# A change to a kernel

A Trainium2 kernel in raw Bass. Each change is traced through the code before it is run; then its result is given, and at the end why.

## The inputs

From the reference program:

~~~python
kernel_name = 'mk_conv_preact_d1_conv_nchw512_e91004'
_drawn_inputs = setup_inputs
def setup_inputs(seed: int = 0):
    np.random.seed(seed)
    _w = jnp.asarray
    def _rec_inputs():
        import jax
        import jax.numpy as jnp
        _gk = jax.random.key(seed)
        x = -7.109e-05 + 0.9999 * jax.random.normal(jax.random.fold_in(_gk, 1), (2, 512, 256, 256), jnp.float32)
        return x
    x = _rec_inputs()
    def _L0_conv_setup():
        import jax, jax.numpy as jnp
        import numpy as np
        B, C, H, W = (2, 512, 256, 256)
        EPS = 1e-05
        def _dwconv(x, k):
            return jax.lax.conv_general_dilated(x, k, window_strides=(1, 1), padding='VALID', dimension_numbers=('NCHW', 'OIHW', 'NCHW'), feature_group_count=x.shape[1])
        def _bn_relu(y, gamma, beta):
            m = jnp.mean(y, axis=(0, 2, 3), keepdims=True)
            v = jnp.var(y, axis=(0, 2, 3), keepdims=True)
            yn = (y - m) * jax.lax.rsqrt(v + EPS)
            return jax.nn.relu(yn * gamma.reshape(1, -1, 1, 1) + beta.reshape(1, -1, 1, 1))
        key = jax.random.key(seed)
        ks = jax.random.split(key, 11)
        inp = {'x': jax.random.normal(ks[0], (B, C, H, W), dtype=jnp.float32), 'w1': jax.random.normal(ks[1], (C, 1, H, 1), dtype=jnp.float32) * 0.05, 'w2': jax.random.normal(ks[2], (C, 1, 1, W), dtype=jnp.float32) * 0.05, 'g1': jax.random.uniform(ks[3], (C,), dtype=jnp.float32) + 0.5, 'b1': jax.random.normal(ks[4], (C,), dtype=jnp.float32) * 0.1, 'g2': jax.random.uniform(ks[5], (C,), dtype=jnp.float32) + 0.5, 'b2': jax.random.normal(ks[6], (C,), dtype=jnp.float32) * 0.1, 'lw1': jax.random.normal(ks[7], (2 * C, C), dtype=jnp.float32) * 0.02, 'lb1': jax.random.normal(ks[8], (2 * C,), dtype=jnp.float32) * 0.02, 'lw2': jax.random.normal(ks[9], (C, 2 * C), dtype=jnp.float32) * 0.02, 'lb2': jax.random.normal(ks[10], (C,), dtype=jnp.float32) * 0.02}
        return inp
    _L0_conv_all = _L0_conv_setup()
    _L0_conv_in = {k: v for k, v in _L0_conv_all.items() if k in ('w1', 'w2', 'g1', 'b1', 'g2', 'b2', 'lw1', 'lb1', 'lw2', 'lb2', )}
    del _L0_conv_all
    return {
        "x": x,
        "L0_conv_w1": _L0_conv_in["w1"],
        "L0_conv_w2": _L0_conv_in["w2"],
        "L0_conv_g1": _L0_conv_in["g1"],
        "L0_conv_b1": _L0_conv_in["b1"],
        "L0_conv_g2": _L0_conv_in["g2"],
        "L0_conv_b2": _L0_conv_in["b2"],
        "L0_conv_lw1": _L0_conv_in["lw1"],
        "L0_conv_lb1": _L0_conv_in["lb1"],
        "L0_conv_lw2": _L0_conv_in["lw2"],
        "L0_conv_lb2": _L0_conv_in["lb2"],
    }
def setup_inputs(seed=0):
    import zlib
    import numpy as np
    out = dict(_drawn_inputs(seed))
    spreads = {}
    factors = {'L0_conv_w1': 3.719,
     'L0_conv_w2': 181.262,
     'L0_conv_g1': 8.0,
     'L0_conv_b1': 17.115,
     'L0_conv_b2': 8.0,
     'L0_conv_lb1': 200.0,
     'L0_conv_lb2': 200.0,
     'L0_conv_g2': 8.0}
    for name, (base, spread) in spreads.items():
        noise = np.random.default_rng([zlib.crc32(name.encode()), seed]).standard_normal(out[name].shape)
        drawn = base * np.exp(spread * noise) if base else spread * noise
        out[name] = jnp.asarray(drawn.astype(out[name].dtype))
    for name, factor in factors.items():
        out[name] = (out[name] * factor).astype(out[name].dtype)
    return out
~~~

## The kernel

This version passes the check below. Parts that the changes do not touch are left out, as marked.

~~~python
import concourse.bass as bass
from concourse import mybir
from contextlib import ExitStack
P = 128
B, C, H, W = 2, 512, 256, 256
G = 32
CG = C // G
E = P // CG
JR = H // E
JH = JR // 2
UNITS = 2 * G
S = 9
HALF = JH * W
QG = 4
Q = G // QG
GB = P // CG
HID = 2 * C
HT = HID // P
CT = C // P
GROUP_N = CG * H * W
BN_N = B * W
EPS = 1e-5
POOL_ROWS = 3
DVE_ROWS = JH - POOL_ROWS
SET = 4
SETS = 4
LEFT = 32
FIRST = UNITS // 2
FG = G // 2
FQ = Q // 2
RING3 = 19
KEPT = 4
HELD = 5
REWORK = FIRST - KEPT
AHEAD = 3
LAST_ORDER = list(range(UNITS - HELD, UNITS)) + list(range(UNITS - HELD))
def slot_of(u, b):
    if u < RING3:
        return u % 3 + 4 * b
    if u < FIRST:
        return u % 4 + 4 * b
    if b == 0:
        return u % 4
    return 8 if u == UNITS - HELD else 4 + u % 2 + 2 * (u >= UNITS - 2)
def rework_slot(r):
    return (8, 6, 7)[r % AHEAD]
def last_slot(i):
    return (8 + i) % S if i < 1 or i % S == 0 else (3 + i % S) % 8
LOADS = [[] for _ in range(S)]
STORES = [[] for _ in range(S)]
for _u in range(FIRST):
    for _b in range(B):
        LOADS[slot_of(_u, _b)].append(("x", _u, _b))
for _u in range(FIRST, UNITS):
    for _b in range(B):
        LOADS[slot_of(_u, _b)].append(("x", _u, _b))
for _r in range(REWORK):
    LOADS[rework_slot(_r)].insert(len(LOADS[rework_slot(_r)]) - 1, ("re", _r))
    STORES[rework_slot(_r)].append(("re", _r))
for _u in range(FIRST - KEPT, UNITS):
    STORES[slot_of(_u, 0)].append(("x", _u, 0))
for _i in range(UNITS):
    if _i >= HELD:
        LOADS[last_slot(_i)].append(("last", _i))
    STORES[last_slot(_i)].append(("last", _i))
def landed(slot, key):
    return 16 * (LOADS[slot].index(key) + 1)
def written(slot, key):
    return 16 * (STORES[slot].index(key) + 1)
def conv_preact(nc, x, w1, w2, g1, b1, g2, b2, w2_rows, lw1, lb1, lw2, lb2, out):
    f32 = mybir.dt.float32
    bf16 = mybir.dt.bfloat16
    ALU = mybir.AluOpType
    ACT = mybir.ActivationFunctionType
    AX = mybir.AxisListType
    x_v = x.rearrange("b (g c) (e j) w -> g (c e) b (j w)", c=CG, e=E)
    out_v = out.rearrange("b (g c) (e j) w -> g (c e) b (j w)", c=CG, e=E)
    with ExitStack() as ctx:
        def sb(name, shape, dt=f32):
            return ctx.enter_context(nc.sbuf_tensor(name, shape, dt))
        def pb(name):
            return ctx.enter_context(nc.psum_tensor(name, [P, 512], f32))
        def sem(name):
            return ctx.enter_context(nc.semaphore(name))
# ... lines 85 to 88 left out
        w1_sb = sb("w1_sb", [P, G, JR])
        w2_c = sb("w2_c", [P, CT, W])
        w2_copy = sb("w2_copy", [P, 2, W])
        spread = sb("spread", [P, GB, P])
        prod = sb("prod", [P, B, POOL_ROWS, W])
        tree = sb("tree", [P, 2, B, POOL_ROWS, LEFT])
        mul_junk = sb("mul_junk", [P, 2, SET, W], mybir.dt.float8e5)
        sq_junk = sb("sq_junk", [P, HALF], mybir.dt.float8e5)
        mixed = sb("mixed", [P, CT, C])
        z = sb("z", [P, 2, B * W])
        w2_sb = z[:].rearrange("p i n -> p (i n)").rearrange("p (g j) -> p g j", g=G)
        prob = z[0:1, 0, :]
        own = sb("own", [P, CG])
        own2 = sb("own2", [P, 2, 2 * CG])
        fold4 = sb("fold4", [P, 32])
        sel = sb("sel", [P, 2, E, 2 * CG])
        ident = sb("ident", [P, P])
        sum_rows = sb("sum_rows", [P, 2, QG, CG])
        row_mask = sb("row_mask", [P, 2])
        share = sb("share", [P, 1])
        one = sb("one", [1, 1])
        minus_half = sb("minus_half", [P, QG * B + B])
        eps = sb("eps", [P, 2])
        y2s = sb("y2s", [P, 2 * QG, B, JR])
        affine_in = sb("affine_in", [P, 4, G])
        affine = sb("affine", [P, 2, 2, Q])
        lb1_sb = sb("lb1_sb", [P, HT])
        bias = sb("bias", [1, C])
        tap_part = sb("tap_part", [P, 2, G])
        tap_sum = sb("tap_sum", [P, 2, 2, Q // 2])
        y_part = sb("y_part", [P, 2, B * W])
        y_sum = sb("y_sum", [P, G, B])
        sq_sum = sb("sq_sum", [P, 2, G, B])
        nmean, var = sb("nmean", [P, QG * B + B]), sb("var", [P, QG * B + B])
        rstd_a = sb("rstd_a", [P, FQ, QG * B + B])
        nmr_a = sb("nmr_a", [P, FQ, QG * B + B])
        rstd_b = sb("rstd_b", [P, FG, 2 * B])
        nmr_b = sb("nmr_b", [P, FG, 2 * B])
        off = sb("off", [P, 2, B])
        bn_st = sb("bn_st", [P, 2, 6])
        bn_mv = sb("bn_mv", [P, 2, 2])
        bn_var = sb("bn_var", [P, 2])
        bn_rstd = sb("bn_rstd", [P, 2])
        bn_a = sb("bn_a", [P, 2])
        bn_m = sb("bn_m", [P, 2])
        bn_b = sb("bn_b", [P, 2])
        dots = sb("dots", [P, Q, B])
        neg_max = sb("neg_max", [1, 1])
        exp_sum = sb("exp_sum", [1, 1])
        prob_c = sb("prob_c", [P, CT])
        prob_g = sb("prob_g", [P, G])
        scale = sb("scale", [P, B, G])
        shift = sb("shift", [P, B, G])
        ps_w2 = [pb("ps_w2_0"), pb("ps_w2_1")]
        ps_part = [pb("ps_part0"), pb("ps_part1")]
        ps_y1 = pb("ps_y1")
        ps_y2 = pb("ps_y2")
        ps_m = pb("ps_m")
        ps_l = pb("ps_l")
        x_loaded = [sem(f"x_loaded{s}") for s in range(S)]
        x_stored = [sem(f"x_stored{s}") for s in range(S)]
        w1_loaded, w2_loaded, w2c_loaded, small_loaded = (
# ... lines 151 to 174 left out
        var_ready, rstd_ready = sem("var_ready"), sem("rstd_ready")
# ... lines 176 to 178 left out
        exp_asked, exp_done = sem("exp_asked"), sem("exp_done")
        prob_ready, prob_turned, prob_copied, prob_spread, prob_taken = (
            sem(n) for n in ("prob_ready", "prob_turned", "prob_copied", "prob_spread", "prob_taken"))
# ... lines 182 to 184 left out
        block = ctx.enter_context(nc.Block())
        def bc(ap, n):
            return ap.unsqueeze(len(ap.shape)).to_broadcast(list(ap.shape) + [n])
        def stage(q, n):
            return 16 * q + n
        def batch_of(g):
            return g // QG if g < FG else FQ + g - FG
        def quad_of_batch(k):
            if k < FQ:
                return k
            g = FG + k - FQ
            if g == G - 1:
                return Q - 1
            return g // QG - 1 if g % QG == 0 and g > FG else None
        def part_of(u):
            return slice((u % 2) * HALF, (u % 2 + 1) * HALF)
        @block.sync
        def _(sp):
            def free_of_statistics(u, b):
                sp.wait_ge(rows_done, SETS * (2 * u + b + 1))
                sp.wait_ge(squared, 2 * u + b + 1)
                if u < FIRST:
                    sp.wait_ge(multiplied, 2 * u + b + 1)
                sp.wait_ge(pe_read_x, u + 1)
            def load(u, b):
                s = slot_of(u, b)
                n = LOADS[s].index(("x", u, b))
                if n == 0 and s in (3, 7):
                    sp.wait_ge(mixed_copied, CT)
                    sp.wait_ge(bias_copied, 1)
                elif n:
                    before = LOADS[s][n - 1]
                    if before in STORES[s]:
                        sp.wait_ge(x_stored[s], written(s, before))
                    else:
                        free_of_statistics(before[1], before[2])
                sp.dma_start(xs[:, s, :], x_v[u // 2, :, b, part_of(u)]).then_inc(x_loaded[s], 16)
            def load_again(r):
                s = rework_slot(r)
                if r >= AHEAD:
                    sp.wait_ge(x_stored[s], written(s, ("re", r - AHEAD)))
                elif r:
                    free_of_statistics(FIRST - 3 + r, 1)
                sp.dma_start(xs[:, s, :], x_v[r // 2, :, 0, part_of(r)]).then_inc(x_loaded[s], 16)
# ... lines 229 to 235 left out
            for i, v in enumerate((g1, b1, g2, b2)):
                sp.dma_start(affine_in[:, i], v.unsqueeze(0).to_broadcast([GB, CG, G])).then_inc(small_loaded, 16)
            sp.dma_start(lb1_sb[:], lb1).then_inc(small_loaded, 16)
            sp.dma_start(bias[:], lb2).then_inc(small_loaded, 16)
# ... lines 240 to 243 left out
            sp.dma_start(lw2_sb, lw2.rearrange("(o p) c -> p o c", p=P)).then_inc(lw2_loaded, 16)
            for u in range(3, FIRST):
                for b in range(B):
                    load(u, b)
            load_again(0)
            load(FIRST, 1)
            load(FIRST + 1, 1)
            load_again(1)
            load_again(2)
            for i in range(0, KEPT, 2):
                u = FIRST - KEPT + i
                sp.wait_ge(scaled_first, i // 2 + 1)
                sp.dma_start(out_v[u // 2, :, 0, part_of(u)], xs[:, slot_of(u, 0), :]
                             ).then_inc(x_stored[slot_of(u, 0)], 16)
            for u in range(FIRST, UNITS):
                load(u, 0)
                if u >= FIRST + 2:
                    load(u, 1)
                if u - FIRST + AHEAD < REWORK:
                    load_again(u - FIRST + AHEAD)
            for i in range(HELD, UNITS):
                s, u = last_slot(i), LAST_ORDER[i]
                if i < S:
                    sp.wait_ge(x_stored[s], written(s, ("x", UNITS - S + i, 0)))
                else:
                    sp.wait_ge(x_stored[s], written(s, ("last", i - S)))
                sp.dma_start(xs[:, s, :], x_v[u // 2, :, 1, part_of(u)]).then_inc(x_loaded[s], 16)
            for s in range(S):
                sp.wait_ge(x_stored[s], 16 * len(STORES[s]))
        @block.gpsimd
        def _(pool):
            n = [0]
            def then_wait(ins):
                n[0] += 1
                ins.then_inc(pool_step, 1)
                pool.wait_ge(pool_step, n[0])
            def select(t, pattern, base, mult, op, fill):
                return nc.gpsimd.affine_select(out=t, in_=t, compare_op=op, fill=fill, base=base,
                                               pattern=pattern, channel_multiplier=mult)
            then_wait(nc.gpsimd.memset(spread[:], 0.0))
            then_wait(select(spread[:].rearrange("p g (c e) -> p g c e", e=E),
                             [[-CG, GB], [-1, CG], [0, E]], 0, 1, ALU.not_equal, 1.0))
            pool.sem_inc(masks_built, 1)
            then_wait(nc.gpsimd.memset(own[:], 1.0))
            then_wait(select(own[:], [[-E, CG]], 0, 1, ALU.is_ge, 0.0))
            then_wait(select(own[:], [[E, CG]], E - 1, -1, ALU.is_ge, 0.0))
            def build(g):
                qp = g // QG % 2
                if g % QG < 2:
                    nc.gpsimd.tensor_copy(taps[:, g % 2, :, CG * (1 - qp):CG * (2 - qp)],
                                          own[:].unsqueeze(1).to_broadcast([P, JR, CG]))
                nc.gpsimd.tensor_tensor(
                    taps[:, g % 2, :, CG * qp:CG * (qp + 1)], own[:].unsqueeze(1).to_broadcast([P, JR, CG]),
                    bc(w1_sb[:, g, :], CG), ALU.mult).then_inc(taps_ready, 1)
            pool.wait_ge(w1_loaded, 16)
            build(0)
            build(1)
            then_wait(nc.gpsimd.memset(own2[:], 0.0))
            then_wait(nc.gpsimd.tensor_copy(own2[:, 0, 0:CG], own[:]))
            then_wait(nc.gpsimd.tensor_copy(own2[:, 1, CG:2 * CG], own[:]))
            then_wait(nc.gpsimd.memset(ident[:], 0.0))
            then_wait(select(ident[:], [[-1, P]], 0, 1, ALU.not_equal, 1.0))
            then_wait(nc.gpsimd.memset(sum_rows[:], 0.0))
            then_wait(select(sum_rows[:], [[CG, 2], [-32, QG], [-1, CG]], -CG, 1, ALU.not_equal, 1.0 / GROUP_N))
            then_wait(nc.gpsimd.memset(share[:], 1.0 / GROUP_N))
            then_wait(nc.gpsimd.memset(one[:], 1.0))
            then_wait(nc.gpsimd.memset(fold4[:], 0.0))
            for a in range(4):
                then_wait(select(fold4[:], [[-1, 32]], -32 * a, 1, ALU.not_equal, 1.0))
            pool.sem_inc(masks_built, 1)
            def tree_unit(u):
                g = u // 2
                for b in range(B):
                    s = slot_of(u, b)
                    pool.wait_ge(x_loaded[s], landed(s, ("x", u, b)))
                    if b == 0:
                        pool.wait_ge(w2_copied, g + 1)
                        if u:
                            pool.wait_ge(tree_done, 2 * u)
                    nc.gpsimd.tensor_tensor(
                        prod[:, b], xs[:, s, DVE_ROWS * W:].rearrange("p (r w) -> p r w", w=W),
                        w2_copy[:, g % 2].unsqueeze(1).to_broadcast([P, POOL_ROWS, W]), ALU.mult
                    ).then_inc(multiplied, 1)
                for b in range(B):
                    pool.wait_ge(multiplied, 2 * u + b + 1)
                    nc.gpsimd.tensor_tensor(prod[:, b, :, 0:128], prod[:, b, :, 0:128], prod[:, b, :, 128:256],
                                            ALU.add).then_inc(added, 1)
                for b in range(B):
                    pool.wait_ge(added, 4 * u + b + 1)
                    nc.gpsimd.tensor_tensor(prod[:, b, :, 0:64], prod[:, b, :, 0:64], prod[:, b, :, 64:128],
                                            ALU.add).then_inc(added, 1)
                if u >= 2:
                    pool.wait_ge(y2_done, u - 1)
                for b in range(B):
                    pool.wait_ge(added, 4 * u + 2 + b + 1)
                    nc.gpsimd.tensor_tensor(tree[:, u % 2, b], prod[:, b, :, 0:32], prod[:, b, :, 32:64],
                                            ALU.add).then_inc(tree_done, 1)
            def group_factors(k):
                q = quad_of_batch(k)
                if k < FQ:
                    r, m, width = rstd_a[:, k], nmr_a[:, k], QG * B + B
                else:
                    r, m, width = rstd_b[:, k - FQ], nmr_b[:, k - FQ], (B if q is None else 2 * B)
                pool.wait_ge(var_ready, k + 1)
                then_wait(nc.gpsimd.tensor_tensor(r[:, 0:width], var[:, 0:width], minus_half[:, 0:width], ALU.pow))
                last = nc.gpsimd.tensor_tensor(m[:, 0:width], nmean[:, 0:width], r[:, 0:width], ALU.mult)
                last.then_inc(rstd_ready, 1)
                if q is not None:
                    pool.wait_ge(rstd_ready, k + 1)
                    if q:
                        pool.wait_ge(z_done, 4 * q)
                    nc.gpsimd.tensor_tensor(
                        off[:], m[:, width - B:width].unsqueeze(1).to_broadcast([P, 2, B]),
                        bc(tap_sum[:, q % 2, :, q // 2], B), ALU.mult).then_inc(off_ready, 1)
            def channel_factors(q):
                pool.wait_ge(bn_ready, q + 1)
                then_wait(nc.gpsimd.tensor_tensor(bn_var[:], bn_mv[:, :, 1], eps[:], ALU.add))
                then_wait(nc.gpsimd.tensor_tensor(bn_rstd[:], bn_var[:], minus_half[:, 0:2], ALU.pow))
                if q:
                    pool.wait_ge(relu_done, 2 * q)
                then_wait(nc.gpsimd.tensor_tensor(bn_a[:], bn_rstd[:], affine[:, :, 0, q], ALU.mult))
                then_wait(nc.gpsimd.tensor_tensor(bn_m[:], bn_mv[:, :, 0], bn_a[:], ALU.mult))
                nc.gpsimd.tensor_tensor(bn_b[:], affine[:, :, 1, q], bn_m[:], ALU.subtract).then_inc(affine_ready, 1)
            def setup(u):
                if u == 0:
                    then_wait(nc.gpsimd.memset(minus_half[:], -0.5))
                    then_wait(nc.gpsimd.memset(eps[:], EPS))
                if u == 1:
                    then_wait(nc.gpsimd.memset(sel[:], 0.0))
                    then_wait(select(sel[:], [[P, 2], [-1, E], [-E, 2 * CG]], 0, 1, ALU.not_equal, 1.0))
                if u == 2:
                    pool.wait_ge(small_loaded, 16 * 6)
                    by_quad = affine_in[:].rearrange("p i (h d a) -> p (i h) d a", d=2, a=QG)
                    then_wait(select(by_quad, [[0, 16], [-CG, 2], [-32, QG]], 0, 1, ALU.is_ge, 0.0))
                    then_wait(select(by_quad, [[0, 16], [CG, 2], [32, QG]], CG - 1, -1, ALU.is_ge, 0.0))
                    pool.sem_inc(masks_built, 1)
            for u in range(FIRST):
                tree_unit(u)
                setup(u)
                if u % 2 == 0 and u:
                    g = u // 2 + 1
                    pool.wait_ge(pe_read_x, 2 * (g - 1))
                    build(g)
                for q in range(FQ - 1):
# ... lines 388 to 393 left out
            for g in range(FG, G):
                if g + 1 < G:
                    pool.wait_ge(pe_read_x, 2 * g)
                    build(g + 1)
                if g % QG == 2 and g // QG - 1 >= FQ:
# ... lines 399 to 402 left out
        def _(pe):
            def spread_w2(g):
                if g >= 2:
                    pe.wait_ge(rows_done, SETS * 4 * (g - 1))
                    if g - 2 < FG:
                        pe.wait_ge(w2_copied, g - 1)
                nc.tensor.matmul(ps_w2[g % 2][:, 0:W], spread[:, g % GB, :], w2_c[:, g // GB, :],
                                 start=True, stop=True).then_inc(w2_ready, 1)
            def convolve(u):
                g, hf = u // 2, u % 2
                s = [slot_of(u, b) for b in range(B)]
                if hf == 0:
                    pe.wait_ge(taps_ready, g + 1)
                    if g >= 2:
                        pe.wait_ge(part_copied, 2 * (g - 1))
                for b in range(B):
                    pe.wait_ge(x_loaded[s[b]], landed(s[b], ("x", u, b)))
                for j in range(JH):
                    a = j % 4
                    last = nc.tensor.matmul(
                        ps_part[g % 2][32 * a:32 * a + 32, :], taps[:, g % 2, hf * JH + j, :],
                        xs[:, s[0]:s[1] + 1:s[1] - s[0], j * W:(j + 1) * W],
                        start=(hf == 0 and j < 4), stop=(hf == 1 and j >= JH - 4))
                last.then_inc(pe_read_x, 1)
            def fold_parts(g):
                q, a = g // QG, g % QG
                pe.wait_ge(part_copied, 2 * (g + 1))
                if a == 0 and q:
                    pe.wait_ge(z_done, 4 * q)
                    if q == FQ:
                        pe.wait_ge(prob_copied, 1)
                nc.tensor.matmul(ps_y1[32 * a:32 * a + 32, :], fold4[:], y_part[:, g % 2],
                                 start=True, stop=True).then_inc(folded, 1)
            def turn_rows(q):
                if q < FQ:
                    pe.wait_ge(y2_done, 2 * QG * (q + 1))
                else:
                    pe.wait_ge(rows_done, SETS * 4 * QG * (q + 1))
                if q:
                    pe.wait_ge(dots_ready, 2 * q)
                for e in range(E):
                    for a in range(QG):
                        last = nc.tensor.matmul(
                            ps_y2[32 * a:32 * a + 32, :].rearrange("p (b e j) -> p b e j", b=B, e=E)[:, :, e],
                            sel[:, q % 2, e, :], y2s[:, (QG * q + a) % (2 * QG)], start=True, stop=True)
                last.then_inc(y2_turned, 1)
            def moments(k):
                q = quad_of_batch(k)
                gs = slice(QG * k, QG * (k + 1)) if k < FQ else slice(FG + k - FQ, FG + k - FQ + 1)
                n = B * (gs.stop - gs.start)
                width = n if q is None else n + B
                pe.wait_ge(squared, 4 * gs.stop)
                pe.wait_ge(part_copied, 2 * gs.stop)
                if k:
                    pe.wait_ge(var_ready, k)
                if k == 0:
                    pe.wait_ge(masks_summed, 1)
                    pe.wait_ge(filter_copied, 1)
                    pe.wait_ge(lw1_copied, 2 * HT)
                if k == FQ:
                    pe.wait_ge(prob_taken, 1)
                d = (gs.start // QG) % 2
                nc.tensor.matmul(ps_m[:, 0:n], row_mask[:, d:d + 1].to_broadcast([P, P]), y_sum[:, gs],
                                 start=True, stop=True)
                for hf in range(2):
                    last = nc.tensor.matmul(ps_m[:, width:width + n], share[:].to_broadcast([P, P]),
                                            sq_sum[:, hf, gs], start=(hf == 0), stop=(hf == 1))
                if q is not None:
                    for a in range(QG):
                        rows, g = slice(32 * a, 32 * a + 32), QG * q + a
                        nc.tensor.matmul(ps_m[rows, n:width], row_mask[:, q % 2:q % 2 + 1].to_broadcast([P, 32]),
                                         y_sum[:, g], start=True, stop=True)
                        for hf in range(2):
                            last = nc.tensor.matmul(ps_m[rows, width + n:2 * width], share[:].to_broadcast([P, 32]),
                                                    sq_sum[:, hf, g], start=(hf == 0), stop=(hf == 1))
                last.then_inc(moments_ready, 1)
            def turn_lw1(o):
                if o:
                    pe.wait_ge(lw1_copied, 2 * o)
                for t in range(CT):
                    last = nc.tensor.transpose(ps_m[:, t * P:(t + 1) * P], lw1_sb[:, t, o, :], ident[:])
                last.then_inc(lw1_turned, 1)
            def mix(t, os):
                if t and os[0] == 0:
                    pe.wait_ge(mixed_copied, t)
                for o in os:
                    last = nc.tensor.matmul(
                        ps_l[:], lw1_sb[:, t, o, :], lw2_sb[:, o, :], start=(o == 0), stop=(o == HT - 1))
                if os[-1] == HT - 1:
                    last.then_inc(mixed_ready, 1)
            def biases():
                pe.wait_ge(mixed_copied, CT)
                pe.wait_ge(small_loaded, 16 * 6)
                for o in range(HT):
                    nc.tensor.matmul(ps_l[0:1, :], lb1_sb[:, o:o + 1], lw2_sb[:, o, :], start=(o == 0), stop=False)
                nc.tensor.matmul(ps_l[0:1, :], one[:], bias[:], start=False, stop=True).then_inc(bias_done, 1)
            def add_logits(q):
                row, h = q // FQ, q % FQ // 2
                if q % FQ == 0:
                    pe.wait_ge(bias_copied, 1)
                    if row:
                        pe.wait_ge(exp_done, row)
                    nc.tensor.matmul(ps_l[0:1, :], one[:], bias[:], start=True, stop=False)
                pe.wait_ge(dots_ready, 2 * (q + 1))
                for b in range(B):
                    last = nc.tensor.matmul(ps_l[0:1, :], dots[:, q, b:b + 1], mixed[:, B * h + b, :],
                                            start=False, stop=(q % FQ == FQ - 1 and b == B - 1))
                if q % FQ == FQ - 1:
                    last.then_inc(logits_ready, 1)
            def spread_prob(row):
                pe.wait_ge(prob_ready, row + 1)
                for t in range(CT):
                    last = nc.tensor.matmul(ps_y1[:, t:t + 1], prob[:, t * P:(t + 1) * P], one[:],
                                            start=True, stop=True)
                last.then_inc(prob_turned, 1)
                pe.wait_ge(prob_copied, row + 1)
                for gl in range(GB):
                    last = nc.tensor.matmul(ps_m[:, gl * CT:(gl + 1) * CT], spread[:, gl, :], prob_c[:],
                                            start=True, stop=True)
                last.then_inc(prob_spread, 1)
            def finish_row(row):
                q = FQ * (row + 1) - 1
                fold_parts(QG * (q + 1) - 1)
                moments(batch_of(QG * (q + 1) - 1))
                turn_rows(q)
                add_logits(q)
                spread_prob(row)
            pe.wait_ge(w2c_loaded, 16)
            pe.wait_ge(masks_built, 1)
            spread_w2(0)
            for u in range(UNITS):
                g, hf = u // 2, u % 2
                convolve(u)
                if hf == 0 and g + 1 < G:
                    spread_w2(g + 1)
                if u == 1:
                    pe.wait_ge(masks_built, 2)
                    pe.wait_ge(taps_summed, 1)
                    sums = tap_part[:].rearrange("p i (h d a) -> p i h d a", d=2, a=QG)
                    for d in range(2):
                        for a in range(QG):
                            last = nc.tensor.matmul(ps_m[32 * a:32 * a + 32, 8 * d:8 * d + 8], own2[:, d],
                                                    sums[:, :, :, d, a], start=True, stop=True)
                    last.then_inc(filter_sums, 1)
                if 2 <= u <= 5:
                    if u == 2:
                        pe.wait_ge(lw1_loaded, 16)
                        pe.wait_ge(filter_copied, 1)
                    turn_lw1(2 * u - 4)
                    turn_lw1(2 * u - 3)
                if 6 <= u <= 13:
                    if u == 6:
                        pe.wait_ge(lw2_loaded, 16)
                        pe.wait_ge(lw1_copied, 2 * HT)
                    mix((u - 6) // 2, range(4 * ((u - 6) % 2), 4 * ((u - 6) % 2) + 4))
                if u == 14:
                    biases()
                if hf == 0 and g % QG == 2:
                    fold_parts(g - 2)
                if hf and g:
                    if g % QG != 1 and g != FG:
                        fold_parts(g - 1)
                    if g >= FG and g < G - 1:
                        moments(batch_of(g))
                    if g % QG == 0 and g != FG:
                        turn_rows(g // QG - 1)
                        if g < FG:
                            moments(batch_of(g - 1))
                    if g % QG == 3 and g >= 7 and g != FG + 3:
                        add_logits(g // QG - 1)
                if u == FIRST - 1:
                    finish_row(0)
            finish_row(1)
        @block.scalar
        def _(act):
            def square(u, b):
                s = slot_of(u, b)
                act.wait_ge(x_loaded[s], landed(s, ("x", u, b)))
                if u or b:
                    act.wait_ge(squared, 2 * u + b)
                nc.scalar.activation(sq_junk[:], xs[:, s, :], ACT.Square,
                                     accum_out=sq_sum[:, u % 2, u // 2, b:b + 1], saturate=False).then_inc(squared, 1)
            def copy_w2(g):
                act.wait_ge(w2_ready, g + 1)
                if g >= 2:
                    act.wait_ge(multiplied, 4 * (g - 1))
                nc.scalar.activation(w2_copy[:, g % 2], ps_w2[g % 2][:, 0:W], ACT.Identity
                                     ).then_inc(w2_copied, 1)
            def copy_parts(g):
                act.wait_ge(pe_read_x, 2 * (g + 1))
                if g >= 2:
                    act.wait_ge(folded, g - 1)
                for b in range(B):
                    nc.scalar.activation(y_part[:, g % 2, b * W:(b + 1) * W], ps_part[g % 2][:, b * W:(b + 1) * W],
                                         ACT.Identity, accum_out=y_sum[:, g, b:b + 1]).then_inc(part_copied, 1)
            def copy_lw1(o):
                act.wait_ge(lw1_turned, o + 1)
                for d in range(2):
                    nc.scalar.activation(
                        lw1_sb[:, :, o, :].rearrange("p t (a d c) -> p d t a c", d=2, a=QG)[:, d],
                        ps_m[:].rearrange("p (t d a c) -> p d t a c", t=CT, d=2, a=QG)[:, d], ACT.Identity
                    ).then_inc(lw1_copied, 1)
            def copy_mixed(t):
                act.wait_ge(mixed_ready, t + 1)
                nc.scalar.activation(mixed[:, t, :], ps_l[:], ACT.Identity).then_inc(mixed_copied, 1)
            def copy_bias():
                act.wait_ge(bias_done, 1)
                nc.scalar.activation(bias[:], ps_l[0:1, :], ACT.Identity).then_inc(bias_copied, 1)
            def normalise(q):
                r = rstd_a[:, q, QG * B:] if q < FQ else rstd_b[
# ... lines 613 to 624 left out
            def rectify(q):
                act.wait_ge(affine_ready, q + 1)
                for i, to in enumerate((z[:, 0], ps_y2[:])):
                    nc.scalar.activation(to, z[:, i], ACT.Relu, scale=bn_a[:, i:i + 1],
                                         bias=bn_b[:, i:i + 1]).then_inc(relu_done, 1)
            def exponential(row):
                act.wait_ge(exp_asked, row + 1)
                nc.scalar.activation(prob, ps_l[0:1, :], ACT.Exp, bias=neg_max[:], accum_out=exp_sum[:]
                                     ).then_inc(exp_done, 1)
            def scaled_by_act(s, g, done, count):
                nc.scalar.activation(xs[:, s, :], xs[:, s, :], ACT.Identity,
                                     scale=scale[:, 0, g:g + 1], bias=shift[:, 0, g:g + 1]).then_inc(done, 1)
                act.wait_ge(done, count)
            def store(u, b, s):
                act.dma_start(out_v[u // 2, :, b, part_of(u)], xs[:, s, :]).then_inc(x_stored[s], 16)
            def rework(r):
                s = rework_slot(r)
                act.wait_ge(x_loaded[s], landed(s, ("re", r)))
                scaled_by_act(s, r // 2, reworked, r + 1)
                store(r, 0, s)
            def store_first(u):
                act.wait_ge(scaled_first, u - FIRST + 1 + KEPT // 2)
                store(u, 0, slot_of(u, 0))
            copy_w2(0)
            for u in range(FIRST):
                for b in range(B):
# ... lines 651 to 661 left out
                    for q in range(FQ - 1):
                        if 2 * u + b == stage(q, 23):
                            normalise(q)
                        if 2 * u + b == stage(q, 27):
                            rectify(q)
            copy_parts(FG - 1)
            normalise(FQ - 1)
            rectify(FQ - 1)
            exponential(0)
            act.wait_ge(coefs_ready, 1)
            for i in range(1, KEPT, 2):
                u = FIRST - KEPT + i
                scaled_by_act(slot_of(u, 0), u // 2, scaled_kept, i // 2 + 1)
                store(u, 0, slot_of(u, 0))
            for r in range(AHEAD):
                rework(r)
            for u in range(FIRST, UNITS):
                for b in range(B):
                    square(u, b)
                    if b == 0 and u % 2 == 0 and u > FIRST:
                        store_first(u - 2)
                        store_first(u - 1)
                    if b == 0 and u > FIRST and u - FIRST - 1 + AHEAD < REWORK:
                        rework(u - FIRST - 1 + AHEAD)
                    if b and u % 2:
                        copy_parts(u // 2)
                    for q in range(FQ, Q - 1):
                        if 2 * u + b == stage(q, 23):
                            normalise(q)
                        if 2 * u + b == stage(q, 27):
                            rectify(q)
            normalise(Q - 1)
            store_first(UNITS - 2)
            rectify(Q - 1)
            store_first(UNITS - 1)
            exponential(1)
            for i, u in enumerate(LAST_ORDER):
                act.wait_ge(scaled_last, i + 1)
                store(u, 1, last_slot(i))
        @block.vector
        def _(dve):
            n = [0]
            def then_wait(ins):
                n[0] += 1
                ins.then_inc(dve_step, 1)
                dve.wait_ge(dve_step, n[0])
            def setup(h):
                if h == 1:
                    dve.wait_ge(w1_loaded, 16)
                    dve.wait_ge(w2_loaded, 16)
                    for i, w in enumerate((w1_sb[:], w2_sb)):
                        last = nc.vector.tensor_reduce(tap_part[:, i], w, AX.X, ALU.add)
                    last.then_inc(taps_summed, 1)
                if h == 3:
                    dve.wait_ge(filter_sums, 1)
                    nc.vector.tensor_copy(tap_sum[:].rearrange("p d i h -> p (d i h)"), ps_m[:, 0:2 * Q]
                                          ).then_inc(filter_copied, 1)
                if h == 6:
                    dve.wait_ge(masks_built, 3)
                    nc.vector.tensor_reduce(row_mask[:], sum_rows[:].rearrange("p d a c -> p d (a c)"), AX.X, ALU.add)
                    nc.vector.tensor_reduce(
                        affine[:].rearrange("p i k q -> p (i k q)"),
                        affine_in[:].rearrange("p i (q a) -> p (i q) a", a=QG), AX.X, ALU.add
                    ).then_inc(masks_summed, 1)
            sets = [0]
            def multiply_rows(u, b):
                g, s = u // 2, slot_of(u, b)
                dve.wait_ge(x_loaded[s], landed(s, ("x", u, b)))
                if u % 2 == 0 and b == 0:
                    if g < FG:
                        dve.wait_ge(w2_copied, g + 1)
                    else:
                        dve.wait_ge(w2_ready, g + 1)
                    if g % QG == 0 and g >= 2 * QG:
                        dve.wait_ge(y2_turned, g // QG - 1)
                rows = DVE_ROWS if u < FIRST else JH
                for first in range(0, rows, SET):
                    if sets[0] >= 2:
                        dve.wait_ge(rows_done, sets[0] - 1)
                    for j in range(first, min(first + SET, rows)):
                        row = (u % 2) * JH + j
                        last = nc.vector.scalar_tensor_tensor(
                            out=mul_junk[:, sets[0] % 2, j - first, :], in0=xs[:, s, j * W:(j + 1) * W], scalar=1.0, saturate=False,
                            in1=ps_w2[g % 2][:, 0:W], op0=ALU.mult, op1=ALU.mult,
# ... lines 746 to 748 left out
            def finish_rows(u):
                first = (u % 2) * JH + DVE_ROWS
                dve.wait_ge(tree_done, 2 * (u + 1))
                nc.vector.tensor_reduce(y2s[:, u // 2 % (2 * QG), :, first:first + POOL_ROWS], tree[:, u % 2],
                                        AX.X, ALU.add).then_inc(y2_done, 1)
            def group_moments(k):
                if k < FQ:
# ... lines 756 to 759 left out
                if k:
                    dve.wait_ge(rstd_ready, k)
                then_wait(nc.vector.tensor_scalar(nmean[:, 0:width], ps_m[:, 0:width], -1.0, None, ALU.mult))
                then_wait(nc.vector.scalar_tensor_tensor(
                    out=var[:, 0:width], in0=ps_m[:, 0:width], scalar=1.0, in1=nmean[:, 0:width],
                    op0=ALU.mult, op1=ALU.mult))
                then_wait(nc.vector.tensor_tensor(ps_m[:, 64:64 + width], ps_m[:, width:2 * width], var[:, 0:width],
                                                  ALU.add))
                nc.vector.tensor_scalar(var[:, 0:width], ps_m[:, 64:64 + width], 0.0, EPS, ALU.max, ALU.add
                                        ).then_inc(var_ready, 1)
            def channel_moments(q):
                if q:
                    dve.wait_ge(affine_ready, q)
                for i in range(2):
                    dve.wait_ge(z_done, 4 * q + 2 * (i + 1))
                    last = nc.vector.bn_stats(bn_st[:, i], z[:, i])
                then_wait(last)
                for i in range(2):
                    last = nc.vector.bn_aggr(bn_mv[:, i], bn_st[:, i])
                last.then_inc(bn_ready, 1)
            def dot_products(q):
                dve.wait_ge(relu_done, 2 * (q + 1))
                for b in range(B):
                    nc.vector.scalar_tensor_tensor(
                        out=z[:, 1, b * W:(b + 1) * W], in0=z[:, 0, b * W:(b + 1) * W], scalar=1.0,
                        in1=ps_y2[:, b * W:(b + 1) * W], op0=ALU.mult, op1=ALU.mult,
                        accum_out=dots[:, q, b:b + 1]).then_inc(dots_ready, 1)
            def softmax(row):
                dve.wait_ge(logits_ready, row + 1)
                then_wait(nc.vector.reduce_max(neg_max[:], ps_l[0:1, :], AX.X))
                nc.vector.tensor_scalar(neg_max[:], neg_max[:], -1.0, None, ALU.mult).then_inc(exp_asked, 1)
                dve.wait_ge(exp_done, row + 1)
                then_wait(nc.vector.reciprocal(exp_sum[:], exp_sum[:]))
                nc.vector.tensor_scalar(prob, prob, exp_sum[:], None, ALU.mult).then_inc(prob_ready, 1)
                dve.wait_ge(prob_turned, row + 1)
                nc.vector.tensor_copy(prob_c[:], ps_y1[:, 0:CT]).then_inc(prob_copied, 1)
                dve.wait_ge(prob_spread, row + 1)
            p_of_group = ps_m[:, 0:G].rearrange("p (l t) -> p t l", t=CT)
            def coefficients_first_half(row):
                p_a = p_of_group[:, 0:CT // 2].rearrange("p t (q a) -> p t q a", a=QG)
                views = [t[:, row, 0:FG].rearrange("p (t q a) -> p t q a", t=CT // 2, a=QG) for t in (scale, shift)]
                facts = [t[:, :, row:QG * B:B].rearrange("p (t q) a -> p t q a", t=CT // 2) for t in (rstd_a, nmr_a)]
                for t in range(CT // 2):
                    nc.vector.tensor_tensor(views[0][:, t], facts[0][:, t], p_a[:, t], ALU.mult)
                    last = nc.vector.tensor_tensor(views[1][:, t], facts[1][:, t], p_a[:, t], ALU.mult)
                return last
            def coefficients_second_half(row):
                views = [t[:, row, FG:].rearrange("p (t l) -> p t l", l=GB) for t in (scale, shift)]
                facts = [t[:, :, row].rearrange("p (t l) -> p t l", l=GB) for t in (rstd_b, nmr_b)]
                nc.vector.tensor_tensor(views[0], facts[0], p_of_group[:, CT // 2:], ALU.mult)
                return nc.vector.tensor_tensor(views[1], facts[1], p_of_group[:, CT // 2:], ALU.mult)
            def scaled_by_dve(s, b, g):
                return nc.vector.tensor_scalar(xs[:, s, :], xs[:, s, :], scale[:, b, g:g + 1], shift[:, b, g:g + 1],
                                               ALU.mult, ALU.add)
            def coefficients_of_group(g):
                dve.wait_ge(rstd_ready, batch_of(g) + 1)
                k = g - FG
                nc.vector.tensor_scalar(scale[:, 0, g:g + 1], rstd_b[:, k, 0:1], prob_g[:, g:g + 1], 1.0,
                                        ALU.mult, ALU.add)
                then_wait(nc.vector.tensor_scalar(shift[:, 0, g:g + 1], nmr_b[:, k, 0:1], prob_g[:, g:g + 1], None,
                                                  ALU.mult))
            def scale_first(u):
                scaled_by_dve(slot_of(u, 0), 0, u // 2).then_inc(scaled_first, 1)
# ... lines 823 to 840 left out
            then_wait(coefficients_first_half(0))
            nc.vector.tensor_scalar(scale[:, 0, 0:FG], scale[:, 0, 0:FG], 1.0, None, ALU.add).then_inc(coefs_ready, 1)
            nc.vector.tensor_copy(prob_g[:].rearrange("p (t l) -> p t l", l=GB), p_of_group).then_inc(prob_taken, 1)
            dve.wait_ge(coefs_ready, 1)
            for i in range(0, KEPT, 2):
# ... lines 846 to 869 left out
            then_wait(coefficients_second_half(1))
            then_wait(nc.vector.tensor_scalar(scale[:, 1], scale[:, 1], 1.0, None, ALU.add))
            for i, u in enumerate(LAST_ORDER):
                s = last_slot(i)
# ... lines 874 to 876 left out
def kernel(**inputs):
# ... lines 878 to 881 left out
    def by_partition(w):
        return w.reshape(G, CG, E, -1).transpose(1, 2, 0, 3).reshape(P, G, -1)
# ... lines 884 to 894 left out
    for name, v in laid.items():
        arrays[f"in_{name}"] = np.ascontiguousarray(v)
        args.append(nc.dram_tensor(f"in_{name}", v.shape, mybir.dt.from_np(v.dtype), kind="ExternalInput").ap())
    out = nc.dram_tensor("out_0", (B, C, H, W), mybir.dt.float32, kind="ExternalOutput").ap()
# ... lines 899 to 902 left out
~~~

## The check

Each version is built for the chip and then run in the instruction-level simulator with its race detector on. The run must end, and the outputs must be finite and agree with the reference within bounds. A version can fail by a data race, a semaphore race, a deadlock, NaN or inf, wrong values, a read of memory that it has not written, or a refusal by the build. The simulator fills memory that was never written with NaN and refuses most reads of bytes that still belong to an earlier tile. The race detector takes semaphore waits and drains, with what follows from them, as order. Queue order serves between TensorE's matmuls and transposes, except in the row-tile case below; on another engine it does not order a compute instruction's write after an earlier compute instruction's read, whatever the distance. It also counts as data races, when nothing orders them, two engines on one PSUM bank and 32-partition quadrant, reads included; two matmuls from different row tiles of one tiling mode into one bank and quadrant; and two Pool instructions in which different Q7 cores both read or both write the same 16 partitions, the cores being counted from each operand's start partition. A wait on an engine's compute instruction covers its earlier compute instructions. Most reads of SBUF or PSUM bytes last written under another tensor's name are refused, padding included.

## Change 1, to the kernel above

~~~diff
--- before.py
+++ after.py
@@ -33,6 +33,7 @@
 HELD = 5
 REWORK = FIRST - KEPT
 AHEAD = 3
+REWORK_AT = [u for u in range(FIRST + 1, UNITS - 4) if u not in (FIRST + 9, FIRST + 18)]
 LAST_ORDER = list(range(UNITS - HELD, UNITS)) + list(range(UNITS - HELD))
 def slot_of(u, b):
     if u < RING3:
@@ -41,11 +42,11 @@
         return u % 4 + 4 * b
     if b == 0:
         return u % 4
-    return 8 if u == UNITS - HELD else 4 + u % 2 + 2 * (u >= UNITS - 2)
+    return 8 if u == UNITS - 3 else 4 + u % 2 + 2 * (u >= UNITS - 2)
 def rework_slot(r):
     return (8, 6, 7)[r % AHEAD]
 def last_slot(i):
-    return (8 + i) % S if i < 1 or i % S == 0 else (3 + i % S) % 8
+    return (5, 4, 8, 6, 7, 0, 1, 2, 3)[i % S]
 LOADS = [[] for _ in range(S)]
 STORES = [[] for _ in range(S)]
 for _u in range(FIRST):
@@ -109,6 +110,8 @@
         one = sb("one", [1, 1])
         minus_half = sb("minus_half", [P, QG * B + B])
         eps = sb("eps", [P, 2])
+        same = sb("same", [P, P])
+        block_mask = sb("block_mask", [P, GB])
         y2s = sb("y2s", [P, 2 * QG, B, JR])
         affine_in = sb("affine_in", [P, 4, G])
         affine = sb("affine", [P, 2, 2, Q])
@@ -135,7 +138,7 @@
         dots = sb("dots", [P, Q, B])
         neg_max = sb("neg_max", [1, 1])
         exp_sum = sb("exp_sum", [1, 1])
-        prob_c = sb("prob_c", [P, CT])
+        prob_m = sb("prob_m", [P, GB, CT])
         prob_g = sb("prob_g", [P, G])
         scale = sb("scale", [P, B, G])
         shift = sb("shift", [P, B, G])
@@ -259,8 +262,8 @@
                 load(u, 0)
                 if u >= FIRST + 2:
                     load(u, 1)
-                if u - FIRST + AHEAD < REWORK:
-                    load_again(u - FIRST + AHEAD)
+                if u + 1 in REWORK_AT:
+                    load_again(AHEAD + REWORK_AT.index(u + 1))
             for i in range(HELD, UNITS):
                 s, u = last_slot(i), LAST_ORDER[i]
                 if i < S:
@@ -345,16 +348,24 @@
                 else:
                     r, m, width = rstd_b[:, k - FQ], nmr_b[:, k - FQ], (B if q is None else 2 * B)
                 pool.wait_ge(var_ready, k + 1)
-                then_wait(nc.gpsimd.tensor_tensor(r[:, 0:width], var[:, 0:width], minus_half[:, 0:width], ALU.pow))
-                last = nc.gpsimd.tensor_tensor(m[:, 0:width], nmean[:, 0:width], r[:, 0:width], ALU.mult)
-                last.then_inc(rstd_ready, 1)
-                if q is not None:
-                    pool.wait_ge(rstd_ready, k + 1)
+                def factors(cols):
+                    then_wait(nc.gpsimd.tensor_tensor(r[:, cols], var[:, cols], minus_half[:, cols], ALU.pow))
+                    return nc.gpsimd.tensor_tensor(m[:, cols], nmean[:, cols], r[:, cols], ALU.mult)
+                def offsets():
                     if q:
                         pool.wait_ge(z_done, 4 * q)
                     nc.gpsimd.tensor_tensor(
                         off[:], m[:, width - B:width].unsqueeze(1).to_broadcast([P, 2, B]),
                         bc(tap_sum[:, q % 2, :, q // 2], B), ALU.mult).then_inc(off_ready, 1)
+                if k < FQ:
+                    then_wait(factors(slice(width - B, width)))
+                    offsets()
+                    factors(slice(0, width - B)).then_inc(rstd_ready, 1)
+                else:
+                    factors(slice(0, width)).then_inc(rstd_ready, 1)
+                    if q is not None:
+                        pool.wait_ge(rstd_ready, k + 1)
+                        offsets()
             def channel_factors(q):
                 pool.wait_ge(bn_ready, q + 1)
                 then_wait(nc.gpsimd.tensor_tensor(bn_var[:], bn_mv[:, :, 1], eps[:], ALU.add))
@@ -368,6 +379,9 @@
                 if u == 0:
                     then_wait(nc.gpsimd.memset(minus_half[:], -0.5))
                     then_wait(nc.gpsimd.memset(eps[:], EPS))
+                    then_wait(nc.gpsimd.memset(block_mask[:], 1.0))
+                    then_wait(select(block_mask[:], [[-CG, GB]], 0, 1, ALU.is_ge, 0.0))
+                    then_wait(select(block_mask[:], [[CG, GB]], CG - 1, -1, ALU.is_ge, 0.0))
                 if u == 1:
                     then_wait(nc.gpsimd.memset(sel[:], 0.0))
                     then_wait(select(sel[:], [[P, 2], [-1, E], [-E, 2 * CG]], 0, 1, ALU.not_equal, 1.0))
@@ -512,14 +526,12 @@
             def spread_prob(row):
                 pe.wait_ge(prob_ready, row + 1)
                 for t in range(CT):
-                    last = nc.tensor.matmul(ps_y1[:, t:t + 1], prob[:, t * P:(t + 1) * P], one[:],
+                    last = nc.tensor.matmul(ps_y1[:, t:t + 1], prob[:, t * P:(t + 1) * P], exp_sum[:],
                                             start=True, stop=True)
                 last.then_inc(prob_turned, 1)
                 pe.wait_ge(prob_copied, row + 1)
-                for gl in range(GB):
-                    last = nc.tensor.matmul(ps_m[:, gl * CT:(gl + 1) * CT], spread[:, gl, :], prob_c[:],
-                                            start=True, stop=True)
-                last.then_inc(prob_spread, 1)
+                nc.tensor.matmul(ps_m[:, 0:G], same[:], prob_m[:].rearrange("p l t -> p (l t)"),
+                                 start=True, stop=True).then_inc(prob_spread, 1)
             def finish_row(row):
                 q = FQ * (row + 1) - 1
                 fold_parts(QG * (q + 1) - 1)
@@ -557,6 +569,8 @@
                     mix((u - 6) // 2, range(4 * ((u - 6) % 2), 4 * ((u - 6) % 2) + 4))
                 if u == 14:
                     biases()
+                if hf == 0 and g % QG == 3 and g >= 7 and g != FG + 3:
+                    add_logits(g // QG - 1)
                 if hf == 0 and g % QG == 2:
                     fold_parts(g - 2)
                 if hf and g:
@@ -568,8 +582,6 @@
                         turn_rows(g // QG - 1)
                         if g < FG:
                             moments(batch_of(g - 1))
-                    if g % QG == 3 and g >= 7 and g != FG + 3:
-                        add_logits(g // QG - 1)
                 if u == FIRST - 1:
                     finish_row(0)
             finish_row(1)
@@ -681,8 +693,8 @@
                     if b == 0 and u % 2 == 0 and u > FIRST:
                         store_first(u - 2)
                         store_first(u - 1)
-                    if b == 0 and u > FIRST and u - FIRST - 1 + AHEAD < REWORK:
-                        rework(u - FIRST - 1 + AHEAD)
+                    if b == 0 and u in REWORK_AT:
+                        rework(AHEAD + REWORK_AT.index(u))
                     if b and u % 2:
                         copy_parts(u // 2)
                     for q in range(FQ, Q - 1):
@@ -718,6 +730,7 @@
                                           ).then_inc(filter_copied, 1)
                 if h == 6:
                     dve.wait_ge(masks_built, 3)
+                    nc.vector.tensor_reduce(same[:], spread[:].rearrange("p l m -> p m l"), AX.X, ALU.add)
                     nc.vector.tensor_reduce(row_mask[:], sum_rows[:].rearrange("p d a c -> p d (a c)"), AX.X, ALU.add)
                     nc.vector.tensor_reduce(
                         affine[:].rearrange("p i k q -> p (i k q)"),
@@ -786,13 +799,12 @@
                         accum_out=dots[:, q, b:b + 1]).then_inc(dots_ready, 1)
             def softmax(row):
                 dve.wait_ge(logits_ready, row + 1)
-                then_wait(nc.vector.reduce_max(neg_max[:], ps_l[0:1, :], AX.X))
-                nc.vector.tensor_scalar(neg_max[:], neg_max[:], -1.0, None, ALU.mult).then_inc(exp_asked, 1)
+                nc.vector.reduce_max(neg_max[:], ps_l[0:1, :], AX.X, negate=True).then_inc(exp_asked, 1)
                 dve.wait_ge(exp_done, row + 1)
-                then_wait(nc.vector.reciprocal(exp_sum[:], exp_sum[:]))
-                nc.vector.tensor_scalar(prob, prob, exp_sum[:], None, ALU.mult).then_inc(prob_ready, 1)
+                nc.vector.reciprocal(exp_sum[:], exp_sum[:]).then_inc(prob_ready, 1)
                 dve.wait_ge(prob_turned, row + 1)
-                nc.vector.tensor_copy(prob_c[:], ps_y1[:, 0:CT]).then_inc(prob_copied, 1)
+                nc.vector.tensor_tensor(prob_m[:], ps_y1[:, 0:CT].unsqueeze(1).to_broadcast([P, GB, CT]),
+                                        bc(block_mask[:], CT), ALU.mult).then_inc(prob_copied, 1)
                 dve.wait_ge(prob_spread, row + 1)
             p_of_group = ps_m[:, 0:G].rearrange("p (l t) -> p t l", t=CT)
             def coefficients_first_half(row):
~~~

### Trace

1. Hunks in order.
- `REWORK_AT`: the units at which reworks 3 and up run.
- `slot_of` and `last_slot`: slots 4 to 8 for the last units; `LOADS`, `STORES`, `x_loaded`, `x_stored` follow.
- New SBUF tensors `same` [P,128] and `block_mask` [P,8]; `prob_c` [P,4] becomes `prob_m` [P,8,4].
- Sync: `load_again` follows `REWORK_AT`.
- Pool `group_factors`: for `k < FQ`, columns 8:10 and `off` come first, then columns 0:8 and `rstd_ready`.
- Pool `setup(0)`: builds `block_mask`.
- PE `spread_prob`: `exp_sum` replaces `one`; one matmul into `ps_m[:, 0:G]` replaces eight.
- PE loop: `add_logits` moves from the odd unit to the even one.
- ACT: `rework` follows `REWORK_AT`.
- DVE: a reduce builds `same`; `softmax` negates in `reduce_max`, skips scaling `prob`, and masks into `prob_m`.

2. Count of reworks. `range(33, 60)` has 27 units; without 41 and 50 there are 25. `REWORK` is 28 and `AHEAD` is 3, so r runs 3..27 with none missing. Indices: 33..40 are 0..7, 42..49 are 8..15, 51..59 are 16..24. Rework 27 is at ACT unit 59, its load at sync unit 58.

3. Can sync and ACT block each other? At sync unit u, `load_again(r)` waits for the store of r-3, which ACT issues at unit u-2 or earlier. At u=32, r=3 waits for rework 0, ahead of ACT's loop. At u=58, r=27 waits for rework 24, index 21, unit 56. `load(58, 0)` waits for the store of (54, 0), issued at ACT unit 56. ACT at unit 56 needs only loads that sync issued earlier, so no cycle forms.

4. Slots at the tail. Batch 1: 59→5, 60→4, 61→8, 62→6, 63→7. `LAST_ORDER` begins 59..63 and `last_slot(0..4)` gives 5,4,8,6,7, which matches. For i=5..8 the slots are 0..3 and the sync wait names `("x", 55+i, 0)`, units 60..63 in slots 0..3. At i=9 slot 5 waits for `("last", 0)`. Slot 8 loads are re 0,3,..,27 and then x(61,1); `load(61, 1)` waits for the store of re 27. Slot 6 has re 25 before x(62,1), slot 7 has re 26 before x(63,1). Slot 5 has x(57,1) before x(59,1), guarded by `free_of_statistics(57, 1)`. List order equals issue order.

5. Convolve slices. For u=59 the slice is `3:6:2`, slots 3 and 5. For u=61 it is `1:9:7`, slots 1 and 8. For u=60, 62, 63 the step is 4. Each picks exactly two slots.

6. Space. The allocations of lines 85 to 88 are left out; uses imply xs 147456 and taps 8192 bytes, with lw1 and lw2 fitting in slots 3 and 7 (first x loads there wait for `mixed_copied`). Adding w1_sb 4096, w2_c 4096, w2_copy 2048, spread 4096, prod 6144, tree 1536, mul_junk 2048, sq_junk 4096, mixed 8192 and z 4096 gives 196096. The rest up to `shift` adds 15296, giving 211392. The change adds 512 + 32 + 112 = 656, giving 212048. The usable space is about 208 KiB, about 212,800. If the small tensors were rounded to 32 bytes, about 400 more, it would still fit. The hidden lines leave a small remainder of doubt.

7. `group_factors` for k<4, width 10. `factors(slice(8, 10))` waits after the pow and, through the outer `then_wait`, after the m product; `off` reads `m[:, 8:10]` behind that wait. Columns 0:8 come next and carry `rstd_ready`. DVE overwrites `nmean` and `var` only after `rstd_ready` k, which covers both earlier Pool reads. `normalise` is partly left out; it reads columns 8:10, written and waited for before `off_ready`.

8. Could `coefficients_first_half(0)` read columns 0:8 of k=3 too early, now that `off_ready` precedes them? The chain is Pool columns 0:8, then Pool `affine_ready` 4, ACT `rectify(3)`, `relu_done`, DVE `dot_products(3)`, and then `softmax`. A wait on the later Pool instruction covers the earlier one, so the reads are ordered.

9. Could `z_done` 4q ahead of `rstd_ready` q+1 deadlock? `normalise(q-1)` runs at ACT step 16q+7 or, for q-1=3, outside k<4. `moments(q)` is issued at u=8q+9, or after u=31 for q=3; both are later than unit 8q+3. `normalise(q-1)` needs group q-1's factors, not group q's. It closes.

10. `block_mask`. The two selects keep p-16l ≥ 0 and 16l+15-p ≥ 0, so it is 1 exactly where p//16 = l. Pool waits for them, then raises `masks_built` to 3, and DVE waits for 3 at h==6. Writers and first reader are ordered.

11. `same`. `spread[p,l,8c+e]` is 1 where p = 16l+c, so the sum over l is 1 where p%16 = m//8. The reduce is followed by the DVE instruction that raises `masks_summed`; `moments(0)` waits for that, long before `spread_prob(0)`. The output element is the sum over p of same[p,m]·prob[p,t]·mask[p,l], which is prob at channel 128t+16l+m//8 in column 4l+t. The eight matmuls gave the same, and `p_of_group` reads that layout.

12. `softmax`. `reduce_max(..., negate=True)` gives minus the maximum if the builder takes that argument; nothing printed shows either way. `exp_sum` is inverted in place behind `exp_done`; PE waits for `prob_ready`, which also orders ACT's write of `prob`. The K=1 matmul gives exp times 1/sum. `exponential(1)` rewrites `exp_sum` after `exp_asked` 2, which follows DVE's wait on `prob_turned` 1. ACT rewrites z after `coefs_ready`, which follows `prob_spread` 1. `prob_m` is rewritten only after that same wait.

13. Operand legality. The product into `prob_m` has one PSUM input and one SBUF input; the Trainium skill's PSUM page allows a VectorE instruction at most one PSUM tensor input. Shapes are all [P,8,4]. The output is fp32 SBUF.

14. Moved `add_logits`. First trip g=7, u=14, q=0, directly after `biases()` and after `convolve(14)` and `spread_w2(8)`. It needs `bias_copied` 1 and `dots_ready` 2. `rectify(0)` is at ACT step 27, unit 13, so the dots need nothing of PE unit 15 unless a hidden DVE step demands it. DVE through unit 15 needs x loads that need pe_read_x at most 13, and Pool's build at u=14 needs 14. `copy_bias`'s place in ACT is left out; were it behind `copy_parts(7)`, which waits for pe_read_x 16, PE would block. No printed line puts it there.

15. Middle and last trips. u=46, q=4: rectify at step 91, unit 45; `copy_parts(22)` needs pe_read_x 46, already reached. `moments(batch_of(23))` now follows, at u=47, and only coefficients of units 46 and up need it. The last is u=62, q=6: rectify at step 123, unit 61. `ps_l` has no other PE writer between these calls, so the accumulation stands.

16. Weighing. Every printed count, slot and wait agrees. The riskiest new access is the earlier `add_logits`, closed for the dots by rectify at step 27 and left to unseen lines for the bias copy. The `negate` argument and the narrow space are lesser doubts. The forecast is a pass.

Verdict before the run: it passes the check (chance of passing: 82 in 100).

### Result

The version passed the check. It also gave the right result on a Trainium2 chip.

## Why change 1 passed

A near version deadlocked:

~~~text
DeadlockException: Deadlock detected!
simulate(): machine quiescent with 18 timeline(s) still parked — deadlock:
  Core 0: ACT waits for PE, PE waits for ACT.
  Core 0: ACT is stuck at I-3881 (Activation, kernel.py:622): bias_done (Sem148) is 0 and must be >= 1. PE I-2179 (Matmult, kernel.py:512) would add 1, but comes 12 instructions after I-2165, where PE is stuck.
  Core 0: PE is stuck at I-2165 (Matmult, kernel.py:519): bias_copied (Sem149) is 0 and must be >= 1. ACT I-3881 (Activation, kernel.py:622) would add 1, but ACT is stuck at it.
[cut]
~~~

From that version to this one:

~~~diff
--- before.py
+++ after.py
@@ -548,6 +548,4 @@
                 if hf == 0 and g + 1 < G:
                     spread_w2(g + 1)
-                if hf == 0 and g % QG == 3 and g >= 7 and g != FG + 3:
-                    add_logits(g // QG - 1)
                 if u == 1:
                     pe.wait_ge(masks_built, 2)
@@ -572,4 +570,6 @@
                 if u == 14:
                     biases()
+                if hf == 0 and g % QG == 3 and g >= 7 and g != FG + 3:
+                    add_logits(g // QG - 1)
                 if hf == 0 and g % QG == 2:
                     fold_parts(g - 2)
~~~

The easiest place to break was PE's queue at u == 14. There g = 7, so the moved condition `hf == 0 and g % QG == 3 and g >= 7` is true and `add_logits(0)` runs in the same trip as `biases()`. Its first act is `pe.wait_ge(bias_copied, 1)`. ACT gives that increment in `copy_bias`, behind `act.wait_ge(bias_done, 1)`, and only the last matmul of `biases()` gives `bias_done`. PE takes its instructions in order, so `biases()` must stand first.

In this version the `add_logits` lines follow `if u == 14: biases()`, so the matmul that raises `bias_done` stands ahead of PE's wait on the queue.

In the near version the same two lines stood directly after `spread_w2(g + 1)`, ahead of `biases()`. Its message shows the cycle: PE is stuck at I-2165 on `bias_copied`, ACT at I-3881 on `bias_done`, and the PE instruction that would add it, I-2179, comes later on the stuck queue. The rule comes from the code and the message: a wait must not precede, on its own in-order queue, the instruction that its increment depends on.

The other wait, `dots_ready` 2, rests on `rectify(0)` at ACT step 27, unit 13. It closes without any PE work of unit 15 in the printed lines.

The trace in hindsight. The forecast was right. Step 14 decided it: it places `add_logits(0)` "directly after `biases()`" and follows both `bias_copied` 1 and `dots_ready` 2. It names the order but does not say that the reverse order would deadlock.

The recounts agree: 25 reworks, the tail slots 5, 4, 8, 6, 7, the 212048 bytes, and rectify steps 27, 91 and 123.

Step 14 left the place of `copy_bias` open, and step 12 left the `negate` argument open. Steps 6 and 7 rested partly on left-out lines. The result settles these for this version: it builds, fits, ends and gives right values, on the chip as well.

To carry over. When a call is moved earlier on an in-order engine queue, check in the first trip where it runs that each semaphore it waits for does not depend, through another engine, on an instruction that now stands behind it on the same queue.
